# A change to a kernel

A Trainium2 kernel in raw Bass for eight cores. Each change is traced through the code before it is run; then its result is given, and at the end why.

## The inputs

From the reference program:

~~~python
kernel_name = 'mk_decoder_postln_d2_seqx_r8_bf7d46'
~~~

The reference program's inputs, by name, type and shape, before any split over the cores:

~~~text
x: float32 [32, 128, 128]
ctx_1024: float32 [32, 128, 128]
fside_BxSx4_0: float32 [32, 128, 4]
L0_attn_Wq: float32 [128, 128]
L0_attn_bq: float32 [128]
L0_attn_Wk: float32 [32, 128]
L0_attn_bk: float32 [32]
L0_attn_Wv: float32 [32, 128]
L0_attn_bv: float32 [32]
L0_attn_Wo: float32 [128, 128]
L0_attn_bo: float32 [128]
L0_xattn_Wq: float32 [128, 1024]
L0_xattn_Wk: float32 [128, 1024]
L0_xattn_Wv: float32 [128, 1024]
L0_xattn_Wo: float32 [1024, 128]
L0_ffn_switch_w: float32 [128, 8]
L0_ffn_switch_b: float32 [8]
L0_ffn_w1: float32 [8, 128, 512]
L0_ffn_b1: float32 [8, 512]
L0_ffn_w2: float32 [8, 512, 128]
L0_ffn_b2: float32 [8, 128]
L1_attn_w_qkv: float32 [3072, 128]
L1_attn_w_out: float32 [128, 1024]
L1_attn_b_out: float32 [128]
L1_xattn_Wq: float32 [1024, 128]
L1_xattn_bq: float32 [1024]
L1_xattn_Wk: float32 [1024, 128]
L1_xattn_bk: float32 [1024]
L1_xattn_Wv: float32 [1024, 128]
L1_xattn_bv: float32 [1024]
L1_xattn_Wo: float32 [128, 1024]
L1_xattn_bo: float32 [128]
L1_xattn_Wg: float32 [16, 8]
L1_xattn_bg: float32 [16]
L1_ffn_router_w: float32 [128, 8]
L1_ffn_router_b: float32 [8]
L1_ffn_w1: float32 [8, 128, 512]
L1_ffn_b1: float32 [8, 512]
L1_ffn_w2: float32 [8, 512, 128]
L1_ffn_b2: float32 [8, 128]
~~~

## The kernel

This version passes the check below. Parts that the changes do not touch are left out, as marked.

~~~python
from contextlib import ExitStack
import numpy as np
import concourse.bass as bass
from concourse import mybir
# ... lines 5 to 10 stand in the diff
NCORES = 8
NB = 32 // NCORES
S = 128
D = 128
H = 16
G = 4
HG = H // G
E = 8
F = 512
FC = F // 128
HB = 2
HALVES = NB // HB
# ... lines 23 to 25 left out
NEG = -1e30
TWO_PI_HI = 6.28125
# ... lines 28 to 57 stand in the diff
    (("experts1", 3),),
)
class Core:
    def __init__(self, nc, stack, dram):
        self.nc, self.stack, self.dram = nc, stack, dram
        self.sems = {}
        self.freed = {}
        self.started = self.sem("constants_set")
        self.stored = self.sem("outputs_stored")
        self.bank = [stack.enter_context(nc.psum_tensor(f"bank{i}", [128, 512], F32)) for i in range(8)]
        self.x_all = self.sb("x_all", [128, NB * D])
        self.xT_all = self.sb("xT_all", [128, NB * S])
        self.cT_all = self.sb("cT_all", [128, NB * S])
        self.logits_all = self.sb("logits_all", [128, NB * E])
        self.ident = self.sb("ident", [128, 128])
        self.half_power = self.sb("half_power", [128, HB])
        self.eps_tile = self.sb("eps_tile", [128, HB])
        self.zeros = self.sb("zeros", [128, 1])
        self.quarter_turn = self.sb("quarter_turn", [128, 1])
        self.half = self.sb("half", [128, 1])
        self.dve_mark = self.sb("dve_mark", [128, 1])
        self.att_wo = self.sb("att_wo", [128, H * 64 // 128, D])
# ... lines 80 to 96 stand in the diff
        self.s_x = self.sem("x_loaded")
# ... lines 98 to 104 stand in the diff
        return (stack or self.stack).enter_context(self.nc.sbuf_tensor(name, shape, dt))
    def sem(self, name):
        if name not in self.sems:
            self.sems[name] = self.nc.alloc_semaphore(name)
        return self.sems[name]
    def wait_apart(self, v, sem, value):
        v.wait_ge(sem, value)
        v.tensor_copy(self.dve_mark[:, :], self.eps_tile[:, 0:1])
    def take_banks(self, rank, **of):
# ... lines 114 to 132 stand in the diff
def three_products(pe, out, left, right):
    (lh, ll), (rh, rl) = left, right
# ... lines 135 to 137 left out
def claim(engine, before, *banks):
    freed, rank = before
    for bank in banks:
        users = [r for r in range(rank) if bank in freed.get(r, ())]
        if users:
            engine.wait_ge(*freed[users[-1]][bank])
def broadcast_rows(ap, n):
    return bass.AP(tensor=ap.tensor, offset=ap.offset, ap=[[0, n]] + [list(p) for p in ap.ap])
class Geometry:
    NJ = 8
# ... lines 148 to 162 stand in the diff
        used -= BOXES
# ... lines 164 to 171 stand in the diff
        self.s_dist = core.sem("geo_distance_step")
        self.s_floor = core.sem("geo_floor_step")
        self.s_log = core.sem("geo_logs_ready")
        self.s_diff = core.sem("geo_difference_ready")
        self.s_ang = core.sem("geo_angle_step")
        self.s_abs = core.sem("geo_abs_ready")
        self.s_feat = core.sem("geo_features_ready")
        self.s_out = core.sem("geo_stored")
    def load(self, sp):
        sp.dma_start(self.boxes, self.dram["boxes_wide"]).then_inc(self.s_in, 16)
    def store(self, sp):
        for trig, t in enumerate((self.sines, self.cosines)):
            sp.wait_ge(self.s_feat, trig + 1)
            sp.dma_start(self.emb[:, trig, :, :].rearrange("q p w -> p q w"),
                         t.rearrange("p (q w) -> p q w", q=self.PB)).then_inc(self.s_out, 16)
    def pair(self, t, q):
        return t[:, q * self.W:(q + 1) * self.W]
    def by_pairs(self, t, q, r0, r1):
        return self.pair(t, q)[r0:r1].rearrange("p (n m) -> p n m", n=self.NJ)
    def grid(self, t, q, r0, r1):
        return t[r0:r1, q * S:(q + 1) * S].rearrange("p (a n) -> p a n", a=1).broadcast_to([r1 - r0, self.NJ, S])
    def columns(self, t, q, r0, r1):
# ... lines 194 to 200 stand in the diff
            pool.tensor_tensor(self.size, hi, lo, ALU.subtract)
            pool.tensor_tensor(self.size_j, hi_j, lo_j, ALU.subtract).then_inc(self.s_pre, 1)
            pool.wait_ge(self.s_pre, 1)
            pool.tensor_scalar(self.size, self.size, 1.0, 1.0, ALU.mult, ALU.add)
            pool.tensor_scalar(self.size_j, self.size_j, 1.0, 1.0, ALU.mult, ALU.add).then_inc(self.s_pre, 1)
            pool.tensor_tensor(lo[0:K], lo[0:K], hi[0:K], ALU.add)
            pool.tensor_tensor(lo_j[0:K], lo_j[0:K], hi_j[0:K], ALU.add).then_inc(self.s_pre, 1)
# ... lines 208 to 298 stand in the diff
        self.core, self.bank, self.bias, self.router, self.x_ready = core, bank, bias, router, x_ready
        self.b0, self.done = b0, done
        self.steps = 3 + (bias is not None)
        sb = lambda n, shape: core.sb(f"{name}{b0}_{n}", shape, stack=st)
        self.res = sb("res", [128, D])
        self.stats = sb("stats", [128, 6])
        self.mv = sb("mv", [128, 2])
        self.vpe = sb("vpe", [128, 1])
        self.rstd = sb("rstd", [128, 1])
        sem = lambda n: core.sem(f"{name}_{n}")
        self.out_ready = sem("out_ready")
        self.res_step = sem("res_step")
        self.eps_added = sem("eps_added")
        self.rstd_ready = sem("rstd_ready")
        self.xn_ready = sem("xn_ready")
        self.x_turned = sem("x_turned")
        self.x_moved = sem("x_moved")
        if router is not None:
            self.logits_ready = sem("logits_ready")
            self.logits_moved = sem("logits_moved")
    def before(self, b):
# ... lines 320 to 366 left out
class Phase:
    def __init__(self, tensor=None, scalar=None, vector=None, gpsimd=None):
        self.tensor, self.scalar, self.vector, self.gpsimd = tensor, scalar, vector, gpsimd
def rope_phase(core, st, scratch):
    dram = core.dram
    HD, VW = 8, 32
    sb = lambda n, shape: core.sb(f"rope_{n}", shape, stack=st)
    sem = lambda n: core.sem(f"rope_{n}")
    bank_s, bank_p, bank_o, bank_j = core.bank[0:2], core.bank[2], core.bank[3], core.bank[4:6]
    bank_b, bank_t = core.bank[6], core.bank[7]
# ... lines 377 to 379 left out
    shifted = sb("shifted", [128, 2, HG, S])
# ... lines 381 to 385 left out
    first = sb("first", [128, 2 * 192 + 2 * HD])
# ... lines 387 to 389 left out
    wo, bias = out_w[:, 0:D], out_w[:, D:2 * D]
# ... lines 391 to 395 left out
    raw = sb("raw", [128, HG, S])
# ... lines 397 to 399 left out
    s_prj = [sem("projected0"), sem("projected1")]
# ... lines 401 to 406 left out
    s_shift = sem("shifted")
# ... lines 408 to 413 left out
    s_inv = sem("sums_inverted")
# ... lines 415 to 418 left out
    tail = Tail(core, st, "rope", bank_t, bias[:, :], None, lambda b: (core.s_x, 16 * X_LOADS))
    core.take_banks(0, bank0=(s_shift, G * NB), bank1=(s_shift, G * NB), bank2=(s_pT, G * NB), bank3=(s_raw, NB),
                    bank4=(s_mov[0], 2 * NB), bank5=(s_mov[1], NB), bank6=(s_cTm, NB), bank7=(tail.x_moved, NB))
    FIRST_LOADS = 3
    def load(sp):
        sp.dma_start(core.xT_all[:, :], dram["xT"]).then_inc(s_w, 16)
        sp.dma_start(first[:, :], dram["a0_first"]).then_inc(s_w, 16)
        sp.dma_start(core.ident[:, :], dram["identity"]).then_inc(s_w, 16)
# ... lines 427 to 657 left out
        return quarter
# ... lines 659 to 666 stand in the diff
    B0, BEND = NB * layer, NB * (layer + 1)
    HD, CH, FILLS = 64, 8, 3
    SCALE = float(HD) ** -0.5
    sb = lambda n, shape, dt=F32: core.sb(f"cross{layer}_{n}", shape, dt, stack=st)
    sem = lambda n: core.sem(f"cross_{n}")
    bank_s, bank_p, bank_t = core.bank[0:2], core.bank[2], core.bank[6]
    bank_o = core.bank[7 if boxes else 3]
    bank_g = [core.bank[5], core.bank[3]]
    qT = core.qT_mem[:, :, 0:CH * S].rearrange("p a (c n) -> p a c n", c=CH)
    kT = core.kT_mem[:, :, 0:CH * S].rearrange("p a (c n) -> p a c n", c=CH)
# ... lines 677 to 684 stand in the diff
    inv = sb("inv", [128, G, HG])
    rw = sb("router_w", [128, E])
    rb = sb("router_b", [128, E])
    s_w = core.sem(f"cross{layer}_weights_loaded")
    s_prj = [sem("projected0"), sem("projected1")]
# ... lines 690 to 694 left out
    s_inv = sem("sums_inverted")
# ... lines 696 to 701 left out
    bias = None
    if boxes:
        KB = 96
        bias = sb("out_bias", [128, D])
# ... lines 706 to 722 left out
        s_bias = sem("bias_step")
# ... lines 724 to 727 left out
    tail = Tail(core, st, "cross", bank_t, bias[:, :] if boxes else None, (rw[:, :], rb[:, :]), x_before, B0,
                3 * B0)
    before = core.take_banks(
# ... lines 731 to 734 left out
    def bank_j(b, k):
        return core.bank[5 if k == 1 and (not boxes or b == B0) else 4]
    def head(g, i):
        return 8 * (g // 2) + 2 * i + g % 2
    def load(sp):
# ... lines 740 to 757 stand in the diff
            sp.wait_ge(s_box, 2 * (b - 1))
        for trig in range(2):
            for kind in range(2):
                p, r = 64 * trig + 32 * kind, 64 * kind + 32 * par
                sp.dma_start(feats[p:p + 32, par, :, :].rearrange("p a n -> p (a n)"),
                             emb[b // 2, trig, r:r + 32, :]).then_inc(s_feats[par], 16)
    def tensor(pe):
        def fill(k, b, n):
            if boxes and b > B0 and k == 1:
                pe.wait_ge(s_mov[0], FILLS * b + n + 1)
            elif boxes and b > B0 and (b, n) != (B0 + 1, 0):
                pe.wait_ge(s_mov[1], FILLS * b + n)
            elif b > 0 or n > 0:
                pe.wait_ge(s_mov[k], FILLS * b + n)
        def project(b, part, banks):
            if part == 3:
                return
            if part == 0 and 0 in banks:
                pe.wait_ge(*xT_before(b))
            c0 = (b % NB) * S
            for k in banks:
# ... lines 779 to 786 left out
                elif boxes:
# ... lines 788 to 794 stand in the diff
                mm.then_inc(s_prj[k], 1)
        def scores(b, g):
            t, par = G * b + g, b % 2
            for k in range(2):
                pe.wait_ge(s_mov[k], FILLS * (b + 1) - 1)
# ... lines 800 to 834 left out
        def weigh_values(b, half):
# ... lines 836 to 838 left out
            if half == 0:
                for k in range(2):
                    pe.wait_ge(s_mov[k], FILLS * (b + 1))
# ... lines 842 to 847 left out
        def project_out(b):
            pe.wait_ge(s_cTm, 2 * (b + 1))
            if b > B0:
                tail.bank_free(pe, b - 1)
            for c in range(CH):
                mm = pe.matmul(bank_t[:, 0:D], ctxT[:, c, :], wo[:, c, :], start=(c == 0), stop=(c == CH - 1))
            mm.then_inc(tail.out_ready, 1)
        def turn_x(b):
            pe.wait_ge(tail.res_step, tail.before(b) + 1)
# ... lines 857 to 864 stand in the diff
            mm.then_inc(s_bias, 1)
# ... lines 866 to 882 stand in the diff
                project(B0, g, (0, 1))
                return
# ... lines 885 to 891 stand in the diff
                box_weights(b, g - 1)
            if k + 1 < NB and boxes and g > 0:
                project(b + 1, g - 1, (1,))
            if last and g % 2 == 0:
# ... lines 896 to 909 left out
    def vector(v):
# ... lines 911 to 928 left out
        def gate(b, g):
# ... lines 930 to 933 left out
            for X in range(2):
                p = probs[:, g, :, 64 * X:64 * X + 64]
                box = bank_g[X][:, :].rearrange("p (h n) -> p h n", h=8)[:, g % 2:8:2, :]
                ins = v.scalar_tensor_tensor(out=p, in0=box, scalar=CLIP, in1=p, op0=ALU.max, op1=ALU.mult)
# ... lines 938 to 947 left out
        def normalise_probs(b, g):
            t = G * b + g
            if boxes:
                gate(b, g)
                v.wait_ge(s_sum, G * (b - B0) + g + 1)
            else:
                v.wait_ge(s_exp, t + 1)
            v.reciprocal(inv[:, g, :], sums[:, g, :]).then_inc(s_inv, 1)
            v.wait_ge(s_inv, t + 1)
            v.tensor_tensor(probs[:, g, :, :], probs[:, g, :, :], inv[:, g, :].rearrange("p (h a) -> p h a", a=1)
                            .broadcast_to([128, HG, S]), ALU.mult).then_inc(s_norm, 1)
# ... lines 959 to 964 left out
        def split_box_bias():
# ... lines 966 to 979 left out
            for part in range(3):
                r = 32 * part
                v.tensor_copy(bg_wide[r:r + 1, :, :], bg_part[r:r + 1, part, :].rearrange("p (h n) -> p h n", n=1)
                              .broadcast_to([1, H, 64])).then_inc(s_bg, 1)
        def quarter(k, g):
            b = B0 + k
            now, last, older = 0 <= k < NB, 0 <= k - 1 < NB, k >= 2
# ... lines 987 to 990 left out
            if k == -2:
# ... lines 992 to 1000 stand in the diff
                    v.wait_ge(s_w, 16 * len(wl))
                    if boxes:
                        v.wait_ge(s_bq, 1)
# ... lines 1004 to 1009 stand in the diff
            if g == 0 and older:
                tail.residual(v, b - 2)
            if k + 1 < NB and boxes and g > 0:
                empty(b + 1, g - 1)
            if g == 1 and older:
# ... lines 1015 to 1028 stand in the diff
            if part == 3:
                return
            par = b % 2
            act.wait_ge(s_prj[k], FILLS * b + part + 1)
# ... lines 1033 to 1042 left out
            for c in range(4):
                ins = act.activation(dst[:, par, 4 * k + c, :], bank_j(b, k)[:, c * S:(c + 1) * S], ACT.Identity,
                                     bias=(bq, bk)[part][:, 4 * k + c:4 * k + c + 1], scale=(SCALE, 1.0)[part])
# ... lines 1046 to 1072 left out
        def quarter(k, g):
            b = B0 + k
            now, last, older = 0 <= k < NB, 0 <= k - 1 < NB, k >= 2
# ... lines 1076 to 1104 left out
    def gpsimd(pool):
        def quarter(k, g):
            if (k, g) == (-3, 3):
                pool.wait_ge(s_ch, 1)
                pool.tensor_tensor(c_parts[1][:, :], core.cT_all[:, :], c_parts[0][:, :].bitcast(F32), ALU.subtract)\
                    .then_inc(s_cl, 1)
            if g == 0 and k >= 2:
                tail.rsqrt(pool, B0 + k - 2)
# ... lines 1113 to 1119 stand in the diff
    GATE_STEPS, GATE_EXP = (9, 18), (2, 8)
    def __init__(self, core):
        self.core = core
        sb, sem = core.sb, lambda n: core.sem("experts_" + n)
# ... lines 1124 to 1126 left out
        self.w2 = sb("experts_w2", [128, E, FC, D])
# ... lines 1128 to 1160 left out
        self.s_bias = sem("bias_added")
# ... lines 1162 to 1167 left out
        for layer in range(2):
# ... lines 1169 to 1183 left out
    def load_w2(self, sp, layer):
        if layer > 0:
            sp.wait_ge(self.s_y, E * HALVES * layer)
        for e in range(E):
            sp.dma_start(self.w2[:, e, :, :],
                         self.core.dram[f"f{layer}_w2"][e].rearrange("(c p) n -> p c n", p=128))\
                .then_inc(self.s_w2, 16)
# ... lines 1191 to 1209 left out
    def layer(self, layer, tail, tail_batches):
        core = self.core
        top2 = layer == 1
        func = ACT.Relu if top2 else ACT.Gelu_apprx_tanh
        bank_h, at_y = core.bank[0:2], (3, 5) if top2 else (7,)
        STEPS = E * HALVES
        before = core.take_banks(2 + 3 * layer, bank0=(self.s_a, FC * STEPS * (layer + 1)),
# ... lines 1217 to 1230 left out
        def tensor(pe):
# ... lines 1232 to 1256 left out
            def quarter(k, g):
                tile, e, i = step_of(k, g)
                first, last = i % STEPS == 0, i % STEPS == STEPS - 1
# ... lines 1260 to 1271 left out
        def scalar(act):
# ... lines 1273 to 1281 left out
            def quarter(k, g):
# ... lines 1283 to 1293 left out
                elif e == E - 1 and i % STEPS < STEPS - 1:
                    high(tile + 1)
                for c in range(FC):
# ... lines 1297 to 1303 stand in the diff
            def low(tile):
                v.wait_ge(self.s_xh, tile + 1)
                v.tensor_tensor(self.xl[:, tile % 2, :], tokens(core.xT_all, tile),
                                self.xh[:, tile % 2, :].bitcast(F32), ALU.subtract).then_inc(self.s_xl, 1)
            def choose(tile, part):
# ... lines 1309 to 1317 left out
                def step(ins):
# ... lines 1319 to 1356 left out
            def add_bias(tile, e):
# ... lines 1358 to 1361 left out
                for t in range(HB):
                    at = self.acc[:, tile % 2, t, :]
                    from_ = tokens(core.x_all, tile)[:, t * D:(t + 1) * D] if e == 0 else at
                    ins = v.scalar_tensor_tensor(out=at, in0=self.b2[:, e * D:(e + 1) * D],
# ... lines 1366 to 1368 left out
            def add_expert(i):
# ... lines 1370 to 1373 left out
                for t in range(HB):
                    at = self.acc[:, tile % 2, t, :]
                    ins = v.scalar_tensor_tensor(out=at, in0=y_half(i)[:, t * D:(t + 1) * D],
# ... lines 1377 to 1394 left out
            def quarter(k, g):
                tile, e, i = step_of(k, g)
                first, last = i % STEPS == 0, i % STEPS == STEPS - 1
# ... lines 1398 to 1436 left out
def levels_phase(core, st, x_before):
    dram = core.dram
    HD, CH = 64, 8
# ... lines 1440 to 1442 left out
    FILLS = 3
    sb = lambda n, shape, dt=F32: core.sb(f"levels_{n}", shape, dt, stack=st)
    sem = lambda n: core.sem(f"levels_{n}")
    bank_s, bank_j, bank_x = core.bank[2:4], core.bank[4:6], core.bank[6]
    bank_o, bank_t = core.bank[0:2], core.bank[7]
# ... lines 1448 to 1458 stand in the diff
    level_scale = sb("level_scale", [128, 1])
# ... lines 1460 to 1471 left out
    s_xe = sem("x_in_moved")
# ... lines 1473 to 1475 left out
    s_prj = [sem("projected0"), sem("projected1")]
# ... lines 1477 to 1479 left out
    s_shift = sem("shifted")
# ... lines 1481 to 1494 left out
    tail = Tail(core, st, "levels", bank_t, bias[:, :], None, x_before)
    SETS = 7
    COARSE_STEPS = 5
    before = core.take_banks(3, bank0=(s_norm, G * NB), bank1=(s_norm, G * NB), bank2=(s_shift, 2 * NB),
                             bank3=(s_shift, 2 * NB), bank4=(s_mov[0], FILLS * NB), bank5=(s_mov[1], FILLS * NB),
                             bank6=(tail.x_moved, NB), bank7=(tail.res_step, tail.before(NB)))
    def heads(g):
        return [8 * (g % 2) + 2 * i + g // 2 for i in range(HG)]
# ... lines 1503 to 1513 stand in the diff
        if f < 4:
            return copy((qT, kT)[f // 2][:, par, h0:h0 + 4, COARSE:WIDE], bank[:, :].rearrange("p (c n) -> p c n", c=4))
        return copy(val[:, par, 2 * h0:2 * h0 + 8, 0:HD], bank[:, :].rearrange("p (h d) -> p h d", d=HD))
    def tensor(pe):
        def turn_in(b):
            pe.wait_ge(*x_before(b))
            if b > 0:
                pe.wait_ge(s_xe, b)
            pe.transpose(bank_x[:, (b % 2) * S:(b % 2 + 1) * S], core.x_all[:, b * D:(b + 1) * D],
                         core.ident[:, :]).then_inc(s_in, 1)
# ... lines 1524 to 1530 stand in the diff
        def pair_and_four(t, a, z):
            return t[:, a:2 * z - a].rearrange("p (a n) -> p a n", a=2)[:, :, 0:16]
        def scores(b, X):
            r, par = 64 * X, b % 2
            for j in range(2):
                pe.wait_ge(s_mov[j], FILLS * b + 2)
# ... lines 1537 to 1555 left out
        def project(b, *fills):
# ... lines 1557 to 1559 left out
            for f in fills:
                k = f % 2
                if b > 0 or f >= 2:
                    pe.wait_ge(s_mov[k], FILLS * b + f // 2)
# ... lines 1564 to 1569 left out
                else:
# ... lines 1571 to 1577 stand in the diff
            pe.wait_ge(s_near, 2 * b + X + 1)
            pe.wait_ge(s_placed, 2 * b + X + 1)
            if g % 2 == 0:
                for j in range(2):
                    pe.wait_ge(s_mov[j], FILLS * (b + 1))
# ... lines 1583 to 1766 left out
    def vector(v):
# ... lines 1768 to 1771 left out
        def shift(b, X):
# ... lines 1773 to 1776 left out
            for level, scale in enumerate((1.0, level_scale[:, 0:1])):
                ins = v.scalar_tensor_tensor(
# ... lines 1779 to 1916 left out
    phase = Phase(tensor, scalar, vector, gpsimd)
    phase.s_xe = s_xe
    phase.projected = [(s, FILLS * NB) for s in s_prj]
    phase.load, phase.load_weights, phase.tail = load, load_weights, tail
    return phase
def decoder_kernel(nc, dram, out, emb):
    with ExitStack() as stack:
        core = Core(nc, stack, dram)
        experts = Experts(core)
        cross0 = cross_phase(core, stack, 0, lambda b: (rope.tail.xn_ready, b + 1),
                             lambda b: (rope.tail.x_moved, b + 1), "f0_router")
        with ExitStack() as st:
# ... lines 1929 to 1949 stand in the diff
                experts.load_w1(sp, 0, 1)
# ... lines 1951 to 1978 stand in the diff
                    sp.dma_start(out[h * HB:(h + 1) * HB, :, :].rearrange("b p n -> p b n"),
# ... lines 1980 to 2027 left out
def host_arrays(x, ctx_1024, fside_BxSx4_0, **w):
# ... lines 2029 to 2051 left out
    qkv = a["L1_attn_w_qkv"]
# ... lines 2053 to 2073 left out
def kernel(**inputs):
# ... lines 2075 to 2078 left out
    for core in range(NCORES):
        mine = {k: np.asarray(v)[core * NB:(core + 1) * NB] if k in BATCHED else v for k, v in inputs.items()}
        per_core.append({"in_" + k: v for k, v in host_arrays(**mine).items()})
    dram = {k[3:]: nc.dram_tensor(k, v.shape, mybir.dt.from_np(v.dtype), kind="ExternalInput").ap()
            for k, v in per_core[0].items()}
    out = nc.dram_tensor("out_x", (NB, S, D), F32, kind="ExternalOutput").ap()
    emb = nc.dram_tensor("box_features", (NB // 2, 2, 128, 8 * S), F32, kind="Internal").ap()
# ... lines 2086 to 2088 left out
~~~

## The check

Each version is built for the chip and then run in the instruction-level simulator with its race detector on. The run must end, and the outputs must be finite and agree with the reference within bounds. A version can fail by a data race, a semaphore race, a deadlock, NaN or inf, wrong values, a read of memory that it has not written, or a refusal by the build. The simulator fills memory that was never written with NaN and refuses most reads of bytes that still belong to an earlier tile. The race detector takes semaphore waits and drains, with what follows from them, as order. Queue order serves between TensorE's matmuls and transposes, except in the row-tile case below; on another engine it does not order a compute instruction's write after an earlier compute instruction's read, whatever the distance. It also counts as data races, when nothing orders them, two engines on one PSUM bank and 32-partition quadrant, reads included; two matmuls from different row tiles of one tiling mode into one bank and quadrant; and two Pool instructions in which different Q7 cores both read or both write the same 16 partitions, the cores being counted from each operand's start partition. A wait on an engine's compute instruction covers its earlier compute instructions. Most reads of SBUF or PSUM bytes last written under another tensor's name are refused, padding included.

## Change 1, to the kernel above

~~~diff
--- before.py
+++ after.py
@@ -5,6 +5,8 @@
 F32 = mybir.dt.float32
 BF16 = mybir.dt.bfloat16
 F32R = mybir.dt.float32r
+I32 = mybir.dt.int32
+NO_SIGN = 0x7FFFFFFF
 ALU = mybir.AluOpType
 ACT = mybir.ActivationFunctionType
 AX = mybir.AxisListType
@@ -28,30 +30,32 @@
 TWO_PI_LO = 2 * np.pi - 6.28125
 MAGIC = 1.5 * 2.0 ** 23
 ANGLE_MAX = 3.1415925
-DISTANCE_AT, FLOOR_AT, LOG_AT = ((0, 1), (0, 3)), ((0, 3), (1, 1)), (3, 1)
-DIFFERENCE_AT, ANGLE_AT = ((3, 2), (3, 3)), (((3, 3), (4, 0)), ((4, 2), (5, 0)))
-BOUND_AT, SINE_AT, COSINE_AT = ((5, 0), (6, 0)), (7, 3), (8, 0)
+PREPARE_AT, INVERT_AT = (4, 1), (5, 3)
+DISTANCE_AT, FLOOR_AT, LOG_AT = ((6, 1), (7, 1)), ((6, 3), (7, 3)), (8, 0)
+DIFFERENCE_AT = ((8, 1), (8, 2))
+ANGLE_AT = (((8, 3), (9, 0), (9, 1)), ((9, 2), (9, 3), (10, 0)))
+BOUND_AT, SINE_AT = ((10, 1), (10, 2)), (11, 3)
 SCHEDULE = (
-    (("rope", -1), ("geometry", -1)),
-    (("rope", 0), ("geometry", 0)),
-    (("rope", 1), ("geometry", 1)),
-    (("rope", 2), ("geometry", 2), ("split0", 0)),
-    (("rope", 3), ("cross0", -1), ("geometry", 3), ("split0", 1)),
-    (("rope", 4), ("cross0", 0), ("geometry", 4), ("split0", 2)),
-    (("rope", 5), ("cross0", 1), ("geometry", 5), ("split0", 3)),
-    (("rope", 6), ("cross0", 2), ("geometry", 6)),
-    (("cross0", 3), ("experts0", -1), ("geometry", 7)),
-    (("cross0", 4), ("geometry", 8), ("experts0", 0)),
-    (("cross0", 5), ("experts0", 1), ("values0", 0)),
-    (("experts0", 2), ("levels", -1), ("cross1", -3)),
-    (("experts0", 3), ("levels", 0)),
-    (("levels", 1), ("cross1", -2), ("split1", 0), ("split1", 1)),
-    (("levels", 2), ("split1", 2)),
+    (("rope", -1),),
+    (("rope", 0),),
+    (("rope", 1),),
+    (("rope", 2),),
+    (("rope", 3), ("cross0", -1)),
+    (("rope", 4), ("cross0", 0), ("geometry", 4), ("split0", 0)),
+    (("rope", 5), ("cross0", 1), ("geometry", 5), ("split0", 1)),
+    (("rope", 6), ("cross0", 2), ("geometry", 6), ("split0", 2)),
+    (("cross0", 3), ("experts0", -1), ("geometry", 7), ("split0", 3)),
+    (("geometry", 8), ("cross0", 4), ("experts0", 0)),
+    (("cross0", 5), ("experts0", 1), ("values0", 0), ("geometry", 9)),
+    (("experts0", 2), ("levels", -1), ("cross1", -3), ("geometry", 10)),
+    (("experts0", 3), ("geometry", 11), ("levels", 0)),
+    (("levels", 1), ("cross1", -2)),
+    (("levels", 2),),
     (("levels", 3), ("values1", 0), ("cross1", -1)),
-    (("cross1", 0), ("levels", 4), ("split1", 3)),
-    (("cross1", 1),),
-    (("cross1", 2),),
-    (("cross1", 3), ("experts1", -1)),
+    (("cross1", 0), ("levels", 4), ("split1", 0)),
+    (("cross1", 1), ("split1", 1)),
+    (("cross1", 2), ("split1", 2)),
+    (("cross1", 3), ("experts1", -1), ("split1", 3)),
     (("cross1", 4), ("experts1", 0)),
     (("cross1", 5), ("experts1", 1)),
     (("experts1", 2),),
@@ -80,17 +84,17 @@
         self.att_w = [self.sb(f"att_w{n}", [128, H * 64]) for n in "qk"]
         with ExitStack() as first:
             self.att_w.append(self.sb("att_wv", [128, H * 64], stack=first))
-            self.lev_mem = self.sb("lev_mem", [128, 4 * H * 64], stack=first)
+            self.late_mem = self.sb("late_mem", [128, 4 * H * 64], stack=first)
+        self.wv_low = [self.sb("wv_low0", [128, H * 64], F32R)]
+        self.sb("late_wqk_place", [128, 2 * H * 64])
+        self.wv_low.append(self.sb("wv_low1", [128, H * 64], F32R))
+        self.sb("late_wo_place", [128, H * 64])
         self.wv_high = self.sb("wv_high", [128, H * 64], F32R)
-        self.sb("lev_wqk_place", [128, 2 * H * 64])
-        self.wv_low = self.sb("wv_low", [128, H * 64], F32R)
-        self.sb("lev_wo_place", [128, H * 64])
-        self.lev_w = [self.lev_mem[:, i * H * 64:(i + 1) * H * 64] for i in range(3)]
-        self.lev_wo = self.lev_mem[:, 3 * H * 64:4 * H * 64].rearrange("p (c n) -> p c n", n=D)
+        self.late_w = [self.late_mem[:, i * H * 64:(i + 1) * H * 64] for i in range(3)]
+        self.late_wo = self.late_mem[:, 3 * H * 64:4 * H * 64].rearrange("p (c n) -> p c n", n=D)
         self.qT_mem = self.sb("qT_mem", [128, 2, 8 * 192])
         self.kT_mem = self.sb("kT_mem", [128, 2, 8 * 224])
         self.val_mem = self.sb("val_mem", [128, 2, H * 68])
-        self.shifted_mem = self.sb("shifted_mem", [128, 2, HG * S])
         self.probs_mem = self.sb("probs_mem", [128, G, HG * S])
         self.ctx_mem = self.sb("ctx_mem", [128, 2, H, 64])
         self.ctxT_mem = self.sb("ctxT_mem", [128, 8, S])
@@ -98,7 +102,8 @@
         self.s_ctx = self.sem("context_loaded")
         self.att_loaded = self.sem("att_weights_loaded")
         self.lev_loaded = self.sem("lev_weights_loaded")
-        self.s_wv = self.sem("wv_loaded")
+        self.late_loaded = self.sem("late_weights_loaded")
+        self.s_wv = [self.sem("wv_loaded0"), self.sem("wv_loaded1")]
         self.s_wvh = self.sem("wv_high_ready")
         self.s_wvl = self.sem("wv_low_ready")
     def sb(self, name, shape, dt=F32, stack=None):
@@ -114,19 +119,20 @@
         self.freed[rank] = {int(name[4:]): told for name, told in of.items()}
         return self.freed, rank
 def value_weights(core, layer, old_read=()):
+    raw = (core.att_w[2][:, :], core.late_w[2])[layer]
     def scalar(act):
         def quarter(k, g):
             if g == 2 * (1 - layer):
-                act.wait_ge(core.s_wv, 16 * (layer + 1))
+                act.wait_ge(core.s_wv[layer], 16)
                 for read in old_read:
                     act.wait_ge(*read)
-                act.activation(core.wv_high[:, :], core.lev_w[2], ACT.Copy).then_inc(core.s_wvh, 1)
+                act.activation(core.wv_high[:, :], raw, ACT.Copy).then_inc(core.s_wvh, 1)
         return quarter
     def gpsimd(pool):
         def quarter(k, g):
             if g == 2 * (1 - layer):
                 pool.wait_ge(core.s_wvh, layer + 1)
-                pool.tensor_tensor(core.wv_low[:, :], core.lev_w[2], core.wv_high[:, :].bitcast(F32), ALU.subtract)\
+                pool.tensor_tensor(core.wv_low[layer][:, :], raw, core.wv_high[:, :].bitcast(F32), ALU.subtract)\
                     .then_inc(core.s_wvl, 1)
         return quarter
     return Phase(scalar=scalar, gpsimd=gpsimd)
@@ -148,15 +154,15 @@
     PB = NB // 2
     K = 64
     W = NJ * S
-    ANGLE_STEPS = 7 * PB
-    def __init__(self, core, emb, scratch):
+    ANGLE_STEPS = 5 * PB
+    def __init__(self, core, emb):
         NJ, PB, W = self.NJ, self.PB, self.W
         self.core, self.dram, self.emb = core, core.dram, emb
         used = 0
         def part(n):
             nonlocal used
             used += n
-            return core.lev_mem[:, used - n:used]
+            return core.late_mem[:, used - n:used]
         self.pos = part(PB * W)
         BOXES = 2 * PB * (S + NJ)
         self.boxes = part(BOXES)
@@ -164,8 +170,8 @@
         self.lo, self.hi, self.lo_j, self.hi_j = part(PB * S), part(PB * S), part(PB * NJ), part(PB * NJ)
         self.size, self.size_j = part(PB * S), part(PB * NJ)
         self.quarter_turn = core.quarter_turn
-        self.sines, self.cosines = self.pos, core.lev_mem[:, PB * W:2 * PB * W]
-        self.turns, self.off = scratch[:, 0:PB * W], scratch[:, PB * W:2 * PB * W]
+        self.sines, self.cosines = self.pos, core.late_mem[:, PB * W:2 * PB * W]
+        self.turns = self.cosines[:, (PB - 1) * W:PB * W]
         self.s_in = core.sem("geo_boxes_loaded")
         self.s_pre = core.sem("geo_prepared")
         self.s_inv = core.sem("geo_sizes_inverted")
@@ -194,7 +200,7 @@
         return t[r0:r1, q * self.NJ:(q + 1) * self.NJ].rearrange("p (n a) -> p n a", a=1)\
             .broadcast_to([r1 - r0, self.NJ, S])
     def gpsimd(self, pool):
-        K, pos = self.K, self.pos
+        K = self.K
         def prepare():
             lo, hi, lo_j, hi_j = self.lo, self.hi, self.lo_j, self.hi_j
             pool.wait_ge(self.s_in, 16)
@@ -208,91 +214,91 @@
             pool.wait_ge(self.s_pre, 3)
             pool.tensor_scalar(lo[0:K], lo[0:K], 0.5, 0.0, ALU.mult, ALU.add)
             pool.tensor_scalar(lo_j[0:K], lo_j[0:K], 0.5, 0.0, ALU.mult, ALU.add).then_inc(self.s_pre, 1)
-        def distance(q):
-            t = self.by_pairs(pos, q, 0, K)
-            pool.wait_ge(self.s_pre, 4)
-            pool.tensor_tensor(t, self.grid(self.lo, q, 0, K), self.columns(self.lo_j, q, 0, K), ALU.subtract)\
-                .then_inc(self.s_dist, 1)
-            pool.wait_ge(self.s_inv, 1)
-            pool.wait_ge(self.s_dist, 2 * q + 1)
-            pool.tensor_tensor(t, t, self.grid(self.size, q, 0, K), ALU.mult).then_inc(self.s_dist, 1)
-        def angle(q, part):
-            t, m, off, n = self.pair(pos, q), self.pair(self.turns, q), self.pair(self.off, q), 7 * q
-            if part == 0:
-                pool.wait_ge(self.s_log, 2)
-                pool.wait_ge(self.s_diff, q + 1)
-                pool.tensor_scalar(t, t, 100.0, 0.0, ALU.mult, ALU.add).then_inc(self.s_ang, 1)
-                pool.wait_ge(self.s_ang, n + 1)
-                pool.tensor_scalar(m, t, float(1 / (2 * np.pi)), MAGIC, ALU.mult, ALU.add).then_inc(self.s_ang, 1)
-                pool.wait_ge(self.s_ang, n + 2)
-                pool.tensor_scalar(m, m, 1.0, -MAGIC, ALU.mult, ALU.add).then_inc(self.s_ang, 1)
-            else:
-                for step, turn in enumerate((TWO_PI_HI, TWO_PI_LO)):
-                    pool.wait_ge(self.s_ang, n + 3 + 2 * step)
-                    pool.tensor_scalar(off, m, -turn, 0.0, ALU.mult, ALU.add).then_inc(self.s_ang, 1)
-                    pool.wait_ge(self.s_ang, n + 4 + 2 * step)
-                    pool.tensor_tensor(t, t, off, ALU.add).then_inc(self.s_ang, 1)
         def quarter(k, g):
-            if (k, g) == (-1, 0):
+            if (k, g) == PREPARE_AT:
                 prepare()
-            for q in range(self.PB):
-                if (k, g) == DISTANCE_AT[q]:
-                    distance(q)
-                for part in range(2):
-                    if (k, g) == ANGLE_AT[q][part]:
-                        angle(q, part)
         return quarter
     def vector(self, v):
         K, pos = self.K, self.pos
+        def distance(q):
+            t = self.by_pairs(pos, q, 0, K)
+            v.wait_ge(self.s_pre, 4)
+            v.tensor_tensor(t, self.grid(self.lo, q, 0, K), self.columns(self.lo_j, q, 0, K), ALU.subtract)\
+                .then_inc(self.s_dist, 1)
+            v.wait_ge(self.s_inv, 1)
+            v.wait_ge(self.s_dist, 2 * q + 1)
+            v.tensor_tensor(t, t, self.grid(self.size, q, 0, K), ALU.mult).then_inc(self.s_dist, 1)
         def floor(q):
             t = self.pair(pos, q)[0:K]
             v.wait_ge(self.s_dist, 2 * q + 2)
-            v.scalar_tensor_tensor(out=t, in0=t, scalar=-1.0, in1=t, op0=ALU.mult, op1=ALU.max)\
-                .then_inc(self.s_floor, 1)
+            v.tensor_scalar(t.bitcast(I32), t.bitcast(I32), NO_SIGN, None, ALU.bitwise_and).then_inc(self.s_floor, 1)
             v.wait_ge(self.s_floor, 2 * q + 1)
             v.tensor_scalar(t, t, 0.001, None, ALU.max).then_inc(self.s_floor, 1)
         def difference(q):
             v.wait_ge(self.s_log, 1)
             v.tensor_tensor(self.by_pairs(pos, q, K, 128), self.grid(self.lo, q, K, 128),
                             self.columns(self.lo_j, q, K, 128), ALU.subtract).then_inc(self.s_diff, 1)
+        def angle(q, part):
+            t, m, n = self.pair(pos, q), self.turns, 5 * q
+            if part == 0:
+                v.wait_ge(self.s_log, 2)
+                v.wait_ge(self.s_diff, q + 1)
+                v.tensor_scalar(t, t, 100.0, None, ALU.mult).then_inc(self.s_ang, 1)
+                v.wait_ge(self.s_ang, n + 1)
+                v.tensor_scalar(m, t, float(1 / (2 * np.pi)), MAGIC, ALU.mult, ALU.add).then_inc(self.s_ang, 1)
+            elif part == 1:
+                v.wait_ge(self.s_ang, n + 2)
+                v.tensor_scalar(m, m, MAGIC, None, ALU.subtract).then_inc(self.s_ang, 1)
+                v.wait_ge(self.s_ang, n + 3)
+                v.scalar_tensor_tensor(out=t, in0=m, scalar=-TWO_PI_HI, in1=t, op0=ALU.mult, op1=ALU.add)\
+                    .then_inc(self.s_ang, 1)
+            else:
+                v.wait_ge(self.s_ang, n + 4)
+                v.scalar_tensor_tensor(out=t, in0=m, scalar=-TWO_PI_LO, in1=t, op0=ALU.mult, op1=ALU.add)\
+                    .then_inc(self.s_ang, 1)
         def bound(q):
             t = self.pair(pos, q)
-            v.wait_ge(self.s_ang, self.ANGLE_STEPS // self.PB * (q + 1))
+            v.wait_ge(self.s_ang, self.ANGLE_STEPS)
             v.tensor_scalar(t, t, ANGLE_MAX, -ANGLE_MAX, ALU.min, ALU.max).then_inc(self.s_abs, 1)
             v.wait_ge(self.s_abs, 2 * q + 1)
-            v.scalar_tensor_tensor(out=self.pair(self.cosines, q), in0=t, scalar=-1.0, in1=t, op0=ALU.mult,
-                                   op1=ALU.max).then_inc(self.s_abs, 1)
+            v.tensor_scalar(self.pair(self.cosines, q).bitcast(I32), t.bitcast(I32), NO_SIGN, None, ALU.bitwise_and)\
+                .then_inc(self.s_abs, 1)
         def quarter(k, g):
-            if (k, g) == (-1, 3):
+            if (k, g) == INVERT_AT:
                 v.wait_ge(self.s_pre, 2)
                 v.reciprocal(self.size[0:K], self.size[0:K]).then_inc(self.s_inv, 1)
             for q in range(self.PB):
-                if (k, g) == FLOOR_AT[q]:
+                if (k, g) == DISTANCE_AT[q]:
+                    distance(q)
+                elif (k, g) == FLOOR_AT[q]:
                     floor(q)
                 elif (k, g) == DIFFERENCE_AT[q]:
                     difference(q)
+                elif (k, g) in ANGLE_AT[q]:
+                    angle(q, ANGLE_AT[q].index((k, g)))
                 elif (k, g) == BOUND_AT[q]:
                     bound(q)
         return quarter
     def scalar(self, act):
         K = self.K
         def logs():
+            act.preload_act_table(ACT.Ln)
             act.wait_ge(self.s_pre, 2)
             act.activation(self.lo[K:128], self.size[K:128], ACT.Ln)
             act.activation(self.lo_j[K:128], self.size_j[K:128], ACT.Ln).then_inc(self.s_log, 1)
             act.wait_ge(self.s_floor, 2 * self.PB)
             act.activation(self.pos[0:K], self.pos[0:K], ACT.Ln).then_inc(self.s_log, 1)
-            act.preload_act_table(ACT.Exp)
+            act.preload_act_table(ACT.Gelu_apprx_tanh)
         def quarter(k, g):
             if (k, g) == LOG_AT:
                 logs()
             elif (k, g) == SINE_AT:
+                act.preload_act_table(ACT.Sin)
                 act.wait_ge(self.s_abs, 2 * self.PB)
                 act.activation(self.sines, self.pos, ACT.Sin).then_inc(self.s_feat, 1)
-            elif (k, g) == COSINE_AT:
                 act.activation(self.cosines, self.cosines, ACT.Sin, bias=self.quarter_turn[:, :], scale=-1.0)\
                     .then_inc(self.s_feat, 1)
-                act.preload_act_table(ACT.Gelu_apprx_tanh)
+                act.preload_act_table(ACT.Exp)
         return quarter
 class Tail:
     def __init__(self, core, st, name, bank, bias=None, router=None, x_ready=None, b0=0, done=0):
@@ -659,8 +665,7 @@
     phase = Phase(tensor, scalar, vector, gpsimd)
     phase.load, phase.load_rest, phase.tail = load, load_rest, tail
     return phase
-def cross_phase(core, st, layer, x_before, xT_before, router, emb=None, scratch=None,
-                fold_after=None, rest_free=None):
+def cross_phase(core, st, layer, x_before, xT_before, router, emb=None, scratch=None, rest_free=None):
     dram = core.dram
     boxes = layer == 1
     w = "x1" if boxes else "x0"
@@ -677,8 +682,9 @@
     val = core.val_mem[:, :, 0:H * HD].rearrange("p a (h d) -> p a h d", h=H)
     probs = core.probs_mem[:, :, :].rearrange("p g (h n) -> p g h n", h=HG)
     ctxT = core.ctxT_mem
-    wq, wk, wv = core.att_w
-    wo = core.att_wo
+    wq, wk, wv = core.late_w if boxes else [t[:, :] for t in core.att_w]
+    wo = core.late_wo if boxes else core.att_wo[:, :, :]
+    w_loaded = (core.late_loaded, 48) if boxes else (core.att_loaded, 64)
     probsT = core.ctx_mem[:, :, :, :].rearrange("p a h d -> p (a h d)").rearrange("p (h n) -> p h n", h=H)
     top = sb("top", [128, 2, HG])
     sums = sb("sums", [128, G, HG])
@@ -740,18 +746,11 @@
         for t, source in wl:
             sp.dma_start(t, source).then_inc(s_w, 16)
     def load_weights(sp):
-        if layer > 0:
-            for k in range(2):
-                sp.wait_ge(s_prj[k], FILLS * B0)
-            sp.wait_ge(tail.out_ready, B0)
-        for t, n in zip(core.att_w, "qk" if boxes else "qkv"):
-            sp.dma_start(t[:, :], dram[f"{w}_w{n}"]).then_inc(core.att_loaded, 16)
-        sp.dma_start(core.att_wo[:, :, :], dram[w + "_wo"].rearrange("(c p) n -> p c n", p=128))\
-            .then_inc(core.att_loaded, 16)
-    def load_value_weights(sp, old_read):
-        for read in old_read:
-            sp.wait_ge(*read)
-        sp.dma_start(core.lev_w[2], dram[w + "_wv"]).then_inc(core.s_wv, 16)
+        if boxes:
+            sp.dma_start(wv, dram[w + "_wv"]).then_inc(core.s_wv[1], 16)
+        for t, n in zip((wq, wk) if boxes else (wq, wk, wv), "qkv"):
+            sp.dma_start(t, dram[f"{w}_w{n}"]).then_inc(w_loaded[0], 16)
+        sp.dma_start(wo, dram[w + "_wo"].rearrange("(c p) n -> p c n", p=128)).then_inc(w_loaded[0], 16)
     def load_feats(sp, b):
         par = b % 2
         if b >= 2:
@@ -788,7 +787,7 @@
                     pe.wait_ge(s_cl, 1)
                     pe.wait_ge(core.s_wvl, 2)
                     mm = three_products(pe, bank_j(b, k)[:, :], [t[:, c0:c0 + S] for t in c_parts],
-                                        [t[:, k * 512:(k + 1) * 512] for t in (core.wv_high, core.wv_low)])
+                                        [t[:, k * 512:(k + 1) * 512] for t in (core.wv_high, core.wv_low[1])])
                 else:
                     mm = pe.matmul(bank_j(b, k)[:, :], core.cT_all[:, c0:c0 + S], wv[:, k * 512:(k + 1) * 512],
                                    start=True, stop=True)
@@ -857,8 +856,6 @@
             tail.turn_x(pe, b, bank_t[:, 0:S])
         def fold_value_bias():
             pe.wait_ge(s_bias, 1)
-            pe.wait_ge(core.att_loaded, 112)
-            pe.wait_ge(*fold_after)
             for c in range(CH):
                 mm = pe.matmul(bank_t[:, 3 * D:4 * D], bv_wide[:, c, :], wo[:, c, :], start=(c == 0),
                                stop=(c == CH - 1))
@@ -866,17 +863,13 @@
         def quarter(k, g):
             b = B0 + k
             now, last, older = 0 <= k < NB, 0 <= k - 1 < NB, k >= 2
-            if k == -3:
-                return
-            if k == -2:
-                if g == 2:
-                    fold_value_bias()
+            if k <= -2:
                 return
             if k == -1:
                 if g == 0:
                     pe.wait_ge(s_w, 16 * len(wl))
                     pe.wait_ge(core.s_ctx, 16)
-                    pe.wait_ge(core.att_loaded, 112 if boxes else 64)
+                    pe.wait_ge(*w_loaded)
                     if boxes:
                         pe.wait_ge(s_bg, 10)
                     claim(pe, before, 4, 5)
@@ -885,7 +878,9 @@
             if k == 0:
                 claim(pe, before, *((0, 1), (5, 3) if boxes else (), (2,), ())[g])
             if k == 1:
-                claim(pe, before, *((7 if boxes else 3,), (), (), (6,))[g])
+                claim(pe, before, *((7 if boxes else 3,), (6,), (), ())[g])
+                if boxes and g == 1:
+                    fold_value_bias()
             if now and g % 2 == 0:
                 scores(b, g)
             if now and boxes and g % 2 == 1:
@@ -992,9 +987,6 @@
                 if g == 1:
                     v.tensor_copy(bv_wide[:, :, :], bv[:, :].rearrange("p (c a) -> p c a", a=1)
                                   .broadcast_to([128, CH, 128])).then_inc(s_bias, 1)
-                elif g == 3:
-                    v.wait_ge(s_bias, 2)
-                    v.tensor_tensor(bias[:, :], bias[:, :], bank_t[:, 3 * D:4 * D], ALU.add).then_inc(s_bias, 1)
                 return
             if k == -1:
                 if g == 0:
@@ -1004,6 +996,13 @@
                 if not boxes:
                     empty(B0, g)
                 return
+            def normalise_previous():
+                if now and g > 0:
+                    normalise_probs(b, g - 1)
+                elif last and g == 0:
+                    normalise_probs(b - 1, 3)
+            if not boxes:
+                normalise_previous()
             if now and g % 2 == 0:
                 largest(b, g)
                 largest(b, g + 1)
@@ -1015,14 +1014,15 @@
                 tail.normalise(v, b - 2)
             if g == 2 and older:
                 tail.move_logits(v, b - 2)
-            if now and g > 0:
-                normalise_probs(b, g - 1)
-            elif last and g == 0:
-                normalise_probs(b - 1, 3)
+            if boxes:
+                normalise_previous()
             if last and not boxes and g % 2 == 0:
                 move_context(b - 1, g // 2)
             if k + 1 < NB and not boxes:
                 empty(b + 1, g)
+            if boxes and (k, g) == (1, 2):
+                v.wait_ge(s_bias, 2)
+                v.tensor_tensor(bias[:, :], bias[:, :], bank_t[:, 3 * D:4 * D], ALU.add).then_inc(s_bias, 1)
         return quarter
     def scalar(act):
         def empty(b, part, k=0):
@@ -1113,7 +1113,6 @@
         return quarter
     phase = Phase(tensor, scalar, vector, gpsimd)
     phase.load, phase.load_weights, phase.load_feats, phase.tail = load, load_weights, load_feats, tail
-    phase.load_value_weights = load_value_weights
     phase.projected = [(s, FILLS * BEND) for s in s_prj]
     return phase
 class Experts:
@@ -1297,7 +1296,7 @@
                     act.wait_ge(self.s_h, 2 * i + c // 2 + 1)
                     act.activation(self.hid[:, i % 2, c, :], hidden_chunk(c), func,
                                    bias=self.b1[:, layer, e, c:c + 1]).then_inc(self.s_a, 1)
-                if e == E - 1 and not top2:
+                if e == E - 1 and i % STEPS < STEPS - 1 and not top2:
                     act.preload_act_table(ACT.Exp)
             return quarter
         def vector(v):
@@ -1448,11 +1447,11 @@
     qT = core.qT_mem[:, :, 0:CH * WIDE].rearrange("p a (c n) -> p a c n", c=CH)
     kT = core.kT_mem[:, :, 0:CH * WIDE].rearrange("p a (c n) -> p a c n", c=CH)
     val = core.val_mem[:, :, :].rearrange("p a (h d) -> p a h d", h=H)
-    shifted = core.shifted_mem[:, :, :].rearrange("p a (h n) -> p a h n", h=16)
+    shifted = core.probs_mem[:, 2:4, :].rearrange("p a (h n) -> p a h n", h=16)
     probs = core.probs_mem[:, 0:2, :].rearrange("p a (h n) -> p a h n", h=16)
     ctx, ctxT = core.ctx_mem, core.ctxT_mem
-    wq, wk = core.lev_w[0:2]
-    wo = core.lev_wo
+    wq, wk = core.att_w[0:2]
+    wo = core.att_wo
     bias = sb("bias", [128, D])
     mask = sb("mask", [128, 2, 32])
     quad = sb("quad", [128, 4])
@@ -1503,11 +1502,14 @@
     def load(sp):
         for t, source in wl:
             sp.dma_start(t, source).then_inc(s_w, 16)
-    def load_weights(sp):
-        sp.dma_start(core.lev_w[2], dram["a1_wv"]).then_inc(core.s_wv, 16)
-        for t, n in zip(core.lev_w, "qk"):
-            sp.dma_start(t, dram[f"a1_w{n}"]).then_inc(core.lev_loaded, 16)
-        sp.dma_start(wo, dram["a1_wo"].rearrange("(c p) n -> p c n", p=128)).then_inc(core.lev_loaded, 16)
+    def load_weights(sp, projected, projected_out):
+        for read in projected:
+            sp.wait_ge(*read)
+        sp.dma_start(core.att_w[2][:, :], dram["a1_wv"]).then_inc(core.s_wv[0], 16)
+        for t, n in zip(core.att_w, "qk"):
+            sp.dma_start(t[:, :], dram[f"a1_w{n}"]).then_inc(core.lev_loaded, 16)
+        sp.wait_ge(*projected_out)
+        sp.dma_start(wo[:, :, :], dram["a1_wo"].rearrange("(c p) n -> p c n", p=128)).then_inc(core.lev_loaded, 16)
     def bank_to_store(copy, par, f):
         bank = bank_j[f % 2]
         h0 = 4 * (f % 2)
@@ -1524,7 +1526,6 @@
         def turn_x(b):
             if b == 0:
                 pe.wait_ge(s_xe, NB)
-                pe.wait_ge(core.sem("cross_bias_step"), 3)
             else:
                 pe.wait_ge(tail.x_moved, b)
             tail.turn_x(pe, b, bank_x[:, 2 * S:3 * S])
@@ -1571,7 +1572,7 @@
                     pe.wait_ge(s_xl, b + 1)
                     pe.wait_ge(core.s_wvl, 1)
                     mm = three_products(pe, bank_j[k][:, :], [t[:, :] for t in x_parts],
-                                        [t[:, k * 512:(k + 1) * 512] for t in (core.wv_high, core.wv_low)])
+                                        [t[:, k * 512:(k + 1) * 512] for t in (core.wv_high, core.wv_low[0])])
                 mm.then_inc(s_prj[k], 1)
         def weigh_values(b, g):
             X = g // 2
@@ -1929,21 +1930,20 @@
             rope = rope_phase(core, st, experts.hid[:, :, :, :].rearrange("p a c n -> p (a c n)"))
         experts0 = experts.layer(0, cross0.tail, 0)
         levels = levels_phase(core, stack, lambda b: (experts.s_xn, b // HB + 1))
-        geometry = Geometry(core, emb, experts.w2[:, :, :, :].rearrange("p e c n -> p (e c n)"))
+        geometry = Geometry(core, emb)
         cross1 = cross_phase(core, stack, 1, lambda b: (levels.tail.xn_ready, b - NB + 1),
                              lambda b: (levels.tail.x_moved, b - NB + 1), "f1_router", emb,
                              experts.hid[:, 0, :, :].rearrange("p c n -> p (c n)"),
-                             (levels.s_xe, NB), (rope.tail.x_moved, NB))
+                             (rope.tail.x_moved, NB))
         experts1 = experts.layer(1, cross1.tail, NB)
         phases = dict(rope=rope, cross0=cross0, experts0=experts0, levels=levels, cross1=cross1, experts1=experts1,
                       split0=experts.split(0), split1=experts.split(1),
-                      values0=value_weights(core, 0, cross0.projected), values1=value_weights(core, 1),
+                      values0=value_weights(core, 0), values1=value_weights(core, 1, levels.projected),
                       geometry=Phase(scalar=geometry.scalar, vector=geometry.vector, gpsimd=geometry.gpsimd))
         with nc.Block() as block:
             @block.sync
             def _(sp):
                 rope.load(sp)
-                geometry.load(sp)
                 rope.load_rest(sp)
                 sp.dma_start(core.cT_all[:, :], dram["ctxT"]).then_inc(core.s_ctx, 16)
                 experts.load_w1(sp, 0, 0)
@@ -1951,28 +1951,27 @@
                 cross0.load(sp)
                 cross0.load_weights(sp)
                 experts.load_small(sp)
+                geometry.load(sp)
                 experts.load_b2(sp, 0)
+                experts.load_w2(sp, 0)
                 experts.load_w1(sp, 0, 2)
                 experts.load_w1(sp, 0, 3)
-                sp.wait_ge(geometry.s_ang, geometry.ANGLE_STEPS)
-                experts.load_w2(sp, 0)
+                sp.wait_ge(rope.tail.x_moved, NB)
+                levels.load(sp)
+                cross1.load(sp)
+                levels.load_weights(sp, cross0.projected, (cross0.tail.out_ready, NB))
                 experts.load_w1(sp, 1, 0)
                 experts.load_w1(sp, 1, 1)
                 geometry.store(sp)
                 sp.wait_ge(geometry.s_out, 32)
-                levels.load_weights(sp)
-                sp.wait_ge(rope.tail.x_moved, NB)
-                levels.load(sp)
-                cross1.load(sp)
+                cross1.load_weights(sp)
                 cross1.load_feats(sp, 0)
                 cross1.load_feats(sp, 1)
-                cross1.load_weights(sp)
                 experts.load_w2(sp, 1)
                 experts.load_b2(sp, 1)
                 experts.load_w1(sp, 1, 2)
+                cross1.load_feats(sp, 2)
                 experts.load_w1(sp, 1, 3)
-                cross1.load_value_weights(sp, levels.projected)
-                cross1.load_feats(sp, 2)
                 cross1.load_feats(sp, 3)
                 for h in range(HALVES):
                     sp.wait_ge(experts.s_xn, HALVES + h + 1)
~~~

### Trace

1. The diff, in order.
   - New constants; geometry times and `SCHEDULE` rows; splits, `values0` and geometry at later rows.
   - SBUF: `lev_mem` becomes `late_mem`, with `wv_low[0]`, `wv_low[1]` and a separate `wv_high`; `shifted_mem` goes.
   - Semaphores `late_loaded` and `s_wv[0..1]`; `value_weights` takes its `raw` per layer.
   - Geometry: distance and angle go from Pool to Vector, with `turns` inside `cosines` and `ANGLE_STEPS` 10.
   - Cross 1 reads `late_w`/`late_wo`; levels reads `att_w`/`att_wo`, with `shifted` in `probs_mem[:, 2:4]`.
   - `fold_value_bias` moves from k=-2 to (1,1) on bank 6; the Vector bias add moves to (1,2); the levels wait on `cross_bias_step` 3 goes.
   - Non-box normalisation moves earlier; a table preload condition changes; the sync queue is reordered.

2. Space. `wv_high` now costs its own 1024 floats per partition (+4 KiB). `shifted_mem` was 2·4·128 = 1024 floats (-4 KiB). The net is zero. After the inner stack closes, `wv_low0` lies on `att_wv`, the wqk place on `late_mem[0:2048]`, `wv_low1` on `late_mem[2048:3072]`, and the wo place on the last 1024.

3. Does `wv_low` damage its source? Pool writes `wv_low[layer]` element for element over `raw`, after `s_wvh` shows that ACT's read of it has ended. For layer 0 the source is DMA-written as `att_wv` after `cross0.projected` (3·4 = 12 on both semaphores), so cross 0's `wv` matmuls are done. For layer 1, ACT waits `s_wv[1]` 16 and `levels.projected` before overwriting `wv_high`; that also follows layer 0's Pool read through `s_wvl` 1. Closed.

4. Weight counts. Cross 0 waits `att_loaded` 64, which is q, k, v, o. Cross 1 waits `late_loaded` 48, which is q, k, o; `wv` goes to `s_wv[1]`. Levels' `wo` overwrite waits `cross0.tail.out_ready` 4, one increment per `project_out`. The late loads follow `s_out` 32, hence both Sin activations, hence all geometry accesses. The counts agree.

5. Geometry buffers, with PB=2 and W=1024. `pos` is 0:2048, the box data ends at 2048+544+272 = 2864, `cosines` is 2048:4096, and `turns` is 3072:4096. Does `turns` hit box data? No, since 3072 > 2864.
   Pair 0's `s_ang` values are 1 to 5. Pair 1 has n=5: scaling gives 6, and the wait for 6 precedes the rewrite of `m`, so pair 0's last read of `m` is covered. `bound` waits 10, so `cosines` is written only after every `lo` and `turns` read. Each Vector read-after-write has its own wait, as the Trainium skill's VectorE page requires. Two-input operands both start at 0 or at 64. The `bitwise_and` on I32 views passes raw bits, which that engine has a mode for. Closed.

6. Geometry against the schedule. `prepare` is at (4,1), `reciprocal` at (5,3), distances at (6,1) and (7,1), floors at (6,3) and (7,3), logs at (8,0), angles up to (10,0), sines at (11,3). Each producer precedes its consumer. The sync queue reaches `geometry.store` after `cross0.projected` and `out_ready` 4; cross 1's weights are wanted at k=-1, four rows after the sines. No cycle shows in the printed lines.

7. `shifted` in `probs_mem[:, 2:4]`. Can cross 1's softmax overwrite it while levels reads? Banks 0 and 1 are claimed at cross 1's (0,0) on levels' `s_norm` G·NB, and levels' normalisation follows its exponentials. Scores therefore come after those reads. Closed.

8. `load_feats(sp, 2)` before `load_w1(1, 3)`: it waits `s_box` 2, from cross 1's first batch, in the row of `split1` 0 or soon after. `split1` 3 comes three rows later. The wait inside `load_w1` is not printed; nothing printed makes a cycle.

9. The value-bias fold, cross 1, k=1.
   - PE (1,1): `claim(pe, before, 6)`, `pe.wait_ge(s_bias, 1)`, eight matmuls into `bank_t[:, 3 * D:4 * D]`, then `s_bias` becomes 2.
   - Vector (1,2): after `normalise_previous()`, it waits 2 and reads `bank_t[:, 3 * D:4 * D]` into `bias`; `s_bias` becomes 3.
   - Is the later `residual` read of `bias` safe on Vector? At (1,3) `normalise_probs` waits `s_inv` from its own reciprocal, issued after the add, and a wait on an engine's compute instruction covers its earlier compute instructions. Closed.

10. Who makes PE wait for that Vector read before bank 6 is written again? The next writer is `project_out(B0)`, writing `bank_t[:, 0:D]`: the same bank and the same quadrants. Its waits are printed whole: `pe.wait_ge(s_cTm, 2 * (b + 1))`, and `tail.bank_free` only `if b > B0`. For b=B0=4 only `s_cTm` 10 holds. The removed `claim` at index 3 of k=1 places its first use at (1,3), though the calling lines are left out.
    In the old code the add ran at k=-2, and levels' `turn_x` waited `cross_bias_step` 3 before using bank 6; that wait is gone and no printed wait on 3 remains.

11. Does another chain cover it? `s_cTm` for cross 1 is not raised by Vector, whose `move_context` is `not boxes`. Batch 4's context needs `normalise_probs(b - 1, 3)`, done on Vector at (1,0), before the bias read.
    Bank 2's claim at (0,2) implies transposes lag normalisation: at (1,3) PE would need group 1, normalised at (1,2) by `normalise_previous()`, just before the add in program order. The second box fill at (1,3) needs group 1's gate, also before the add. `empty(b + 1, 1)` at (1,2) precedes it too. The first signals after the add are from Vector's (1,3): `s_mov[1]`, `s_inv`, `s_norm`. No printed PE wait before `project_out(B0)` reaches them. `s_bias` 2 orders fold before read, not read before the next write.

12. Weighing it. The PSUM page of the Trainium skill counts a TensorE write against a VectorE read of one bank and quadrant as a collision even at disjoint columns, and the check counts such an unordered pair as a data race. Columns 384:512 and 0:128 of bank 6 are that case. The other changes closed. The remaining doubt is an unprinted PE wait in the quarter body. The forecast is a data race on bank 6 between the bias add and cross 1's first output projection.

Verdict before the run: it fails with a data race (chance of passing: 27 in 100).

### Result

The version failed with a data race.

~~~text
PsumBankConflict: PSUM bank conflict (core 0): PE WRITE(bank6) and the earlier DVE READ(bank6) both use PSUM bank 6, partitions 0-31, and nothing orders them: the earlier instruction is DVE instruction #545 and engine PE is only synchronized with DVE instructions through #544.
Prior Instruction I-5163 : DVE TensorTensor wait:S[cross_bias_step]>=2 out=[dt.float32@cross1_out_bias_set:[[128, 128], [1, 128]]] in=[dt.float32@cross1_out_bias_set:[[128, 128], [1, 128]], dt.float32@bank6_set+384:[[512, 128], [1, 128]]] op=AluOpType.add  update:S[cross_bias_step]++1
Current Instruction I-2416 :  PE Matmult wait:S[cross_contextT_ready]>=10 out=[dt.float32@bank6_set:[[512, 128], [1, 128]]] in=[dt.float32@late_mem_set+3072:[[4096, 128], [1, 128]], dt.float32@ctxT_mem_set:[[1024, 128], [1, 128]]] start_tensor_calc=True stop_tensor_calc=False tile_size=(128, 128) tile_position=(0, 0) 
~~~

## Trying a fix

Steps 10 to 12 found this. DVE #545 (`I-5163`) is the bias add reading `bank6` from column 384; `I-2416`, waiting only for `s_cTm` 10, opens `project_out(B0)`. PE is synchronized only through #544, so it needs `s_bias` 3 there.

~~~diff
--- before.py
+++ after.py
@@ -849,4 +849,6 @@
             if b > B0:
                 tail.bank_free(pe, b - 1)
+            elif boxes:
+                pe.wait_ge(s_bias, 3)
             for c in range(CH):
                 mm = pe.matmul(bank_t[:, 0:D], ctxT[:, c, :], wo[:, c, :], start=(c == 0), stop=(c == CH - 1))
~~~

The count runs 1 for `bv_wide`, 2 for the fold, 3 for the add, so the wait orders the Vector read before the projection. It also orders the add's write of `bias` before `residual`, likely through `out_ready`. The add stands in (1,2) and needs PE only through its quarters up to (1,2), so a deadlock is unlikely. The remaining risk is a fault elsewhere that the first stop hid, such as in the moved weights or the sync queue. Chance of passing: 82 in 100.

The patched version passed the check.

The run confirms the cure: with `s_bias` 3 awaited, bank 6 is ordered, and no deadlock or second fault shows in the simulator; the patched version was not run on a chip. The wait adds no order beyond the need. It gives up the overlap of the bias add with cross 1's first output projection. The place of `project_out(B0)` and the add's needs from PE rest on left-out lines.

## Why change 1 failed

The deciding rule is in the Trainium skill's PSUM page and in the check: two engines on one bank and quadrant collide even at disjoint columns. Before the change the add ran at k=-2, and levels' `turn_x` waited `core.sem("cross_bias_step")` for 3 before using bank 6. On a chip an overlap would raise `PSUM_COLLISION` and mostly give wrong read data; whether the timing overlaps there is not run.

The trace in hindsight. The forecast was right, and by the real cause. Steps 10 and 11 decided it: step 10 found the missing wait before `project_out(B0)`, and step 11 found no other printed chain past the add.

Two steps hold a false detail, and neither bears on the verdict. Step 1 puts `values0` at a later row, but it stays in the row of `("cross0", 5)`; only `split0`, `split1` and the geometry work move later. Step 6 puts cross 1's k=-1 four rows after the sines, but the new `SCHEDULE` has it three rows after `("geometry", 11)`. Recounted, `cross0.projected` is 3·4 = 12, `s_cTm` 2·5 = 10, and the box data end at 2048 + 544 + 272 = 2864.

Step 10 rested on left-out calling lines for the place of `project_out`, and step 11 partly inferred the transposes' lag; the message settles that no wait hides there. The trace named no second fault. The patched version keeps the rest of the change, so the doubt in step 8 about `load_w1` is settled for the simulator.

To carry over. When one engine's read or write of a PSUM bank moves next to the bank's regular use, find what orders it before the next access by another engine to the same bank and quadrant, by a direct wait or through a chain of waits. Include the first batch, where a guard such as `b > B0` skips the usual wait.
